# A change to a kernel

A Trainium2 kernel in raw Bass. Each change is traced through the code before it is run; then its result is given, and at the end why.

## The inputs

From the reference program:

~~~python
kernel_name = 'mk_macaron_d1_jaxref_r4_8deaf8'
~~~

The reference program's inputs, by name, type and shape:

~~~text
L0_attn_h: float32 [2, 2048, 256]
L0_attn_down_w: float32 [64, 256]
L0_attn_up_w: float32 [256, 64]
L0_attn_conv_w: float32 [3, 64, 4]
L0_attn_conv_b: float32 [3, 64]
L0_attn_Wr_w: float32 [3, 64, 64]
L0_attn_Wr_b: float32 [3, 64]
L0_attn_Wi_w: float32 [3, 64, 64]
L0_attn_Wi_b: float32 [3, 64]
L0_attn_log_a: float32 [3, 64]
L0_attn_out_w: float32 [3, 64, 64]
L0_attn_norm_w: float32 [3, 64]
L0_ffn_Wr: float32 [256, 8]
L0_ffn_br: float32 [8]
L0_ffn_ln_g: float32 [256]
L0_ffn_ln_b: float32 [256]
L0_ffn_W1: float32 [8, 256, 1024]
L0_ffn_b1: float32 [8, 1024]
L0_ffn_W2: float32 [8, 1024, 256]
L0_ffn_b2: float32 [8, 256]
~~~

## The kernel

This version passes the check below. Parts that the changes do not touch are left out, as marked.

~~~python
from contextlib import ExitStack, nullcontext
import concourse.bass as bass
from concourse import mybir
ALU = mybir.AluOpType
ACT = mybir.ActivationFunctionType
F32 = mybir.dt.float32
BF16 = mybir.dt.bfloat16
I32 = mybir.dt.int32
AX = mybir.AxisListType
ds = bass.ds
P = 128
LN_EPS = 1e-5
RMS_EPS = 1e-6
LOG1P_TERMS = 8
SUB = 24
LN_POW = [984, 1272, 1657, 1969]
LN_WIDE = [1008, 1297, 1681, 1971]
LN_LOGITS = [4080, 5161, 6816, 8377]
LN_KEEP_LOGITS = [1032, 1276, 1705, 2114]
DOWN = [4081, 5162, 6817, 8378]
KEEP_DOWN = [1033, 1278, 1707, 2115]
LN_MOMENTS = [[984, 985], [1272, 1273], [1656, 1657], [1968, 1969]]
LN_TRANSPOSE = [[3984, 4032], [5112, 5136], [6624, 6672], [8232, 8256]]
LN_KEEP = [[984, 1008], [1273, 1275], [1657, 1704], [2042, 2112]]
UP = [[5664, 5736], [7392, 7680], [8736, 8856], [10368, 10440]]
ADD = [[1417, 1440], [1850, 1874], [2209, 2211], [2593, 2616]]
SPREAD = [[4082, 5163, 6818, 8424], [4608, 5810, 7682, 9168], [5160, 6528, 8233, 9840]]
RESCALE = [[1009, 1299, 1729, 2093], [1152, 1444, 1875, 2280], [1296, 1612, 2064, 2429]]
TAP = [[1034, 1321, 1752, 2117], [1176, 1465, 1924, 2282], [1277, 1656, 2043, 2472]]
CONVOLVE = [[1032, 1344, 1752, 2137], [1153, 1464, 1877, 2304], [1298, 1680, 2066, 2472]]
GATES = [[4224, 5496, 7104, 8641], [4776, 5976, 7684, 9312], [5208, 6819, 8376, 10008]]
TANH = [[1056, 1368, 1800, 2161], [1177, 1512, 1925, 2328], [1320, 1706, 2113, 2496]]
GATE_INPUT = [[1080, 1392, 1800, 2210], [1224, 1512, 1970, 2352], [1320, 1728, 2092, 2520]]
ROOT = [[1080, 1417, 1920, 2232], [1224, 1536, 1968, 2376], [1344, 1753, 2116, 2544]]
SCAN = [[1104, 1418, 1848, 2256], [1248, 1560, 2016, 2400], [1368, 1776, 2136, 2544]]
PROJECT = [[4512, 5760, 7440, 9072], [5088, 6336, 8160, 9672], [5568, 7200, 8640, 10296]]
SQUARES = [[1128, 1440, 1922, 2280], [1272, 1608, 2040, 2424], [1369, 1801, 2160, 2592]]
NORMS = [[4560, 5808, 7681, 9120], [5113, 6480, 8208, 9792], [5616, 7248, 8688, 10344]]
RMS_ROOT = [[1129, 1464, 1923, 2281], [1274, 1609, 2041, 2448], [1416, 1921, 2162, 2593]]
INVERSE = [[1128, 1442, 1873, 2259], [1274, 1610, 2042, 2427], [1416, 1849, 2208, 2592]]
R_POW = [[None, None, 0, 72], [1464, 1968, 2280, 2640]]
R_CHOOSE = [[None, None, 48, 97], [1488, 1972, 2328, 2688]]
R_EXP = [[None, None, 72, 120], [1513, 2016, 2329, 2736]]
R_RANKS = [[None, None, 264, 552], [6096, 8088, 9408, 10968]]
R_PLACE = [[None, None, 72, 120], [1536, 2040, 2376, 2736]]
R_COUNTS = [[None, None, 408, 648], [6264, 8209, 9600, 11040]]
R_KEEP_COUNTS = [[None, None, 96, 144], [1561, 2041, 2401, 2760]]
# ... lines 48 to 51 left out
R_TURN_LOGITS = [[None, None, None, 216], [5809, 7683, 9024, 10536]]
R_MOMENTS = [[[None, None], [None, None], [None, None], [1, 49]], [[1441, 1443], [1872, 1876], [2257, 2258], [2594,
    2617]]]
R_SCATTER = [[[None, None, None, None], [None, None, None, None], [73, 120, 168, 216], [264, 312, 360, 408]],
    [[1560, 1608, 1656, 1704], [2040, 2088, 2136, 2160], [2376, 2424, 2472, 2520], [2760, 2808, 2856, 2904]]]
TABLE_PARTS = [[[None, None, None, None, None, None], [168, 216, 217, 264, 265, None]], [[1584, 1608, 1609, 1611,
    1613, 1704], [2065, 2088, 2089, 2090, 2091, 2112], [2424, 2425, 2426, 2428, 2430, 2496], [2761, 2784, 2785,
    2786, 2787, None]]]
LAYER_COLUMNS = 0
EXP_LOG_A = 0
LOG_SIGMOID = 2
def macaron_block(nc, h, down_w, up_w, conv_w, conv_b, gate_r_w, gate_r_b, gate_i_w, gate_i_b, log_a, out_w, norm_w,
                  router_w, router_b, ln_g, ln_b, w1_in, b1_in, w2_in, b2_in, out):
    NB, L, D = h.shape
    NT = NB * L // P
    NC = 4
    HC = NC // 2
    TPC = L // NC // P
    CH = L // NC
    KD = D // P
    E = router_w.shape[1]
    F = w1_in.shape[2]
    FC = F // P
    NL, DO = conv_b.shape
    T = NB * L
    NTH = NT // 2
    TH = T // 2
    FFNS = 2
    REGION = T + P
    PART = E * (P - 1)
    FULL = -(-(TH - PART) // P)
    EARLY = ((FULL,), (4, 9, 8))
    UPTO = ((1, NC - 1), tuple(range(NC)))
    FIRST = [[sum(e[:s]) for s in range(len(e) + 1)] for e in EARLY]
    TAKEN = (P * FULL, T - T // NC - PART)
    LAST = [(T - t + PART) // P for t in TAKEN]
    FIXED = (NT, NT)
    SLOTS = [FIRST[p][-1] + LAST[p] for p in range(FFNS)]
    COUNT = [list(e) + [LAST[p]] for p, e in enumerate(EARLY)]
    WITH = (FULL + E, (TH + PART) // P, (T - T // NC + PART) // P)
    PLACE = [[i + sum(b <= i for b in FIRST[0][1:]) for i in range(SLOTS[0])]]
    PLACE.append([PLACE[0][-1] + 1 + i + sum(b <= i for b in FIRST[1]) for i in range(SLOTS[1])])
    ENTRIES = max(map(max, COUNT))
    TABLES = [(p, s) for p in range(FFNS) for s in range(len(COUNT[p]))]
    EAGER = 4
    LATER = E - EAGER
    W1S = 3
    WE = KD * F
    C_MEAN, C_RS, C_GATE, C_ID = D, D + 1, D + 2, D + 3
    RW = D + 4
    RING = 5
    NJ = NB * TPC
# ... lines 104 to 108 left out
    routed = [nc.dram_tensor(f"routed_rows{f}", [E * REGION, RW], F32, kind="Internal").ap() for f in range(FFNS)]
    x_mid = nc.dram_tensor("x_middle", [T, D], F32, kind="Internal").ap()
    with ExitStack() as ctx:
        def sb(name, shape, dt=F32):
            return ctx.enter_context(nc.sbuf_tensor(name, shape, dt))
        def sem(name):
            return ctx.enter_context(nc.semaphore(name))
        def sems(name, n):
            return [sem(f"{name}{i}") for i in range(n)]
        bank = [ctx.enter_context(nc.psum_tensor(f"bank{i}", [P, 512], F32)) for i in range(8)]
# ... lines 119 to 122 left out
        rows_bcj = rows[:, :].rearrange("p (b c j w) -> p b c j w", b=NB, c=NC, j=TPC)
        ident = sb("ident", [P, P])
        wr = sb("wr", [P, KD * E])
        WC = P // (NB * KD)
# ... lines 127 to 133 left out
        NV = E * FC + 2 * KD + 5 * NL
        vec = sb("vec", [P, NV])
        V_G, V_B = E * FC, E * FC + KD
        V_CB, V_RB, V_IB, V_LA, V_NW = (E * FC + 2 * KD + i * NL for i in range(5))
        U_CB, U_RB, U_IB, U_LS, U_NW, NU = 4, 5, 6, 7, 8, 9
# ... lines 139 to 158 left out
        LARGE = NC * E * ENTRIES
# ... lines 160 to 163 left out
        NS = TPC * NB
        rms_s = sb("rms_s", [P, HC * NS])
        rms_i = sb("rms_i", [P, HC * NS])
        RAW_D = 3 * NL * P
# ... lines 168 to 210 left out
        SEG = max(max(COUNT[0][0] * 3, COUNT[1][-1], 2 * max(EARLY[1])) * E, LATER * COUNT[0][0])
# ... lines 212 to 230 left out
        res = [[sb(f"res{i}_{s}", [P, D]) for s in range(2)] for i in range(2)]
        b_in = [bank[0][:, s * D:(s + 1) * D] for s in range(2)]
        b_hid = [bank[1], bank[2]]
        b_out = [bank[3][:, s * D:(s + 1) * D] for s in range(2)]
        bk = [[bank[4], bank[5]], [bank[6], bank[7]]]
        s_par = sem("params_loaded")
        s_rt = sem("router_weights_loaded")
# ... lines 238 to 304 left out
        N_PAR = 24
        block = ctx.enter_context(nc.Block())
        def tile_of(c, b, j, lo, n):
            return rows[:, (b * NC * TPC + c * TPC + j) * RW + lo:(b * NC * TPC + c * TPC + j) * RW + lo + n]
        def column_of(c, col):
            return rows_bcj[:, :, c, :, col]
        def tables_at(p, s):
            return TABLES.index((p, s)) + 1
        def slots_used(eng, p):
            eng.wait_ge(s_tab, tables_at(p, len(COUNT[p]) - 1))
            return eng.value_load(tab_used[p][0:1, 0:1], min_val=FIXED[p], max_val=SLOTS[p])
        def routed_sem(p, c):
            return s_sc[p][c // HC] if p == 0 else s_sc[p][c]
        def turn(l, c):
            return c // HC * NL + l + 1
        def expert_of(eng, p, i):
            return eng.value_load(tab_b[p][0:1, i:i + 1], min_val=0, max_val=(E - 1) * FC)
        def has_tile(eng, used, p, i):
            return nullcontext() if i < FIXED[p] else eng.If(used > i)
        @block.sync
        def _(sp):
            def second_weights(e):
                sp.dma_start(w2[:, e * WE:(e + 1) * WE].rearrange("p (c d) -> p c d", c=FC),
                             w2_rows[e * F:(e + 1) * F, :].rearrange("(c p) d -> p c d", p=P)).then_inc(s_w, 16)
            def load_parameters():
                n_par = [0]
                def load(dst, src):
                    sp.dma_start(dst, src).then_inc(s_par, 16)
                    n_par[0] += 1
                    if n_par[0] % 6 == 0:
                        second_weights(n_par[0] // 6 - 1)
# ... lines 336 to 353 left out
            def load_x(stage, c, sequences=range(NB)):
                src = x_in if stage == 0 else x_mid
                for b in sequences:
                    t0 = (b * NC + c) * TPC
                    sp.dma_start(rows_t[:, t0:t0 + TPC, 0:D],
                                 src[t0 * P:(t0 + TPC) * P, :].rearrange("(j p) d -> p j d", p=P)
                                 ).then_inc(s_x[stage][c * NB + b], 16)
            def empty_rows(r):
                sp.dma_start(routed[r].rearrange("(e q) w -> q e w", e=E)[0:P, :, :],
                             fill[:, None, :].to_broadcast([P, E, RW])).then_inc(s_fill[r], 16)
            def second_weights_by_use(k):
                eb = sp.value_load(later[0:1, k:k + 1], min_val=EAGER * FC, max_val=(E - 1) * FC)
                sp.dma_start(w2[:, ds(eb * (WE // FC), WE)].rearrange("p (c d) -> p c d", c=FC),
                             w2_rows[ds(eb * (F // FC), F), :].rearrange("(c p) d -> p c d", p=P)).then_inc(s_wl[k], 16)
            def slot_rows(p, i):
                row = sp.value_load(tab_row[p][0:1, i:i + 1], min_val=0, max_val=E * REGION - P)
                if i >= RING:
                    sp.wait_ge(m_s[p][i % RING], i // RING * 16)
                sp.dma_start(pay[p][i % RING][:, :], routed[p][ds(row, P), :]).then_inc(m_pay[p][i % RING], 16)
            def slot_weights(p, i):
                eb = expert_of(sp, p, i)
                if i >= W1S:
                    sp.wait_ge(m_h[p], 2 * (i - W1S) + 2)
                sp.dma_start(w1[i % W1S][:, :].rearrange("p (k f) -> p k f", k=KD),
                             w1_rows[ds(eb * (D // FC), D), :].rearrange("(k p) f -> p k f", p=P)
                             ).then_inc(m_w[p][i % W1S], 16)
            def next_weights(p, i):
                if i in FIRST[p]:
                    sp.wait_ge(s_tab, tables_at(p, FIRST[p].index(i)))
                slot_weights(p, i)
            def next_rows(p, i):
                if i in FIRST[p]:
# ... lines 386 to 388 left out
                    sp.wait_ge(s_tab, tables_at(p, s))
                    for c in range(UPTO[p][s - 1] + 1 if s else 0, UPTO[p][s] + 1):
                        of_sem = NTH * 16 if p == 0 else NJ * 16
                        sp.wait_ge(routed_sem(p, c), of_sem)
                    if i:
# ... lines 394 to 399 left out
            def results_stored(p, used):
                for k in range(RING):
                    sp.wait_ge(m_s[p][k], 16 * len(range(k, used, RING)))
            def first_pass():
                n = SLOTS[0]
                for i in range(n):
                    if i + W1S == FIXED[0]:
                        used = slots_used(sp, 0)
                    if i + W1S < n:
                        with has_tile(sp, used if i + W1S >= FIXED[0] else None, 0, i + W1S):
                            next_weights(0, i + W1S)
                    if i + RING - 1 < n:
                        with has_tile(sp, used if i + W1S >= FIXED[0] else None, 0, i + RING - 3):
                            next_rows(0, i + RING - 1)
                    if i + 2 < LATER:
                        second_weights_by_use(i + 2)
                    if i == 3:
                        empty_rows(0)
                    if i == FIRST[0][1]:
                        empty_rows(1)
                    if i in WITH:
                        for j in range(i - RING, i):
                            with has_tile(sp, used if i + W1S >= FIXED[0] else None, 0, j):
                                sp.wait_ge(m_s[0][j % RING], j // RING * 16 + 16)
                        load_x(1, WITH.index(i))
            def between_passes():
                used = slots_used(sp, 0)
                for i in range(EARLY[1][0]):
                    next_rows(1, i)
                for u in range(FIXED[0], SLOTS[0] + 1):
                    with sp.If(used == u):
                        for i in range(W1S):
                            last = max(j for j in range(u) if j % W1S == i)
                            sp.wait_ge(m_h[0], 2 * last + 2)
                            next_weights(1, i)
                        results_stored(0, u)
                load_x(1, NC - 1)
            def last_pass():
                n = SLOTS[1]
                for i in range(FIXED[1] - W1S):
                    next_weights(1, i + W1S)
                    next_rows(1, i + RING - 1)
                used = slots_used(sp, 1)
                def tail(i):
                    with sp.If(used == i):
                        results_stored(1, i)
                    if i < n:
                        with sp.If(used > i):
                            next_weights(1, i)
                            if i + 2 < n:
                                next_rows(1, i + 2)
                            tail(i + 1)
                next_rows(1, FIXED[1] + 1)
                tail(FIXED[1])
# ... lines 454 to 477 left out
        def _(pool):
            g = nc.gpsimd
            g.memset(ident[:, :], 0.0)
            pool.drain()
            g.affine_select(out=ident[:, :], in_=ident[:, :], compare_op=ALU.not_equal, fill=1.0, base=0,
                            pattern=[[-1, P]], channel_multiplier=1).then_inc(s_c1, 1)
            g.memset(tri_f[:, :], 1.0)
# ... lines 485 to 511 left out
            def powers(m, c):
                pool.wait_ge(s_mv[m], c + 1)
                k = m > 0 and m == LN
                n = NJ if k else 2 * NJ
                g.tensor_tensor(inv_std[k][c % 2][:, 0:n], var_eps[k][c % 2][:, 0:n], minus_half[:, 0:n], ALU.pow
                                ).then_inc(s_pow[m], 1)
            def route(f, c, part):
                pool.wait_ge(s_ds[f], c + 1)
                for k in range(2 * part, 2 * part + 2):
                    t = (k // TPC * NC + c) * TPC + k % TPC
                    g.indirect_dma_start(
                        out=routed[f], out_offset=bass.IndirectOffsetOnAxis(ap=dest[:, t:t + 1], axis=0),
                        in_=rows[:, t * RW:(t + 1) * RW], in_offset=None,
                        bounds_check=E * REGION - 1, oob_is_err=False).then_inc(routed_sem(f, c), 16)
            last_token = pool.to_reg(T - 1)
            def store(p, i):
                pool.wait_ge(m_r[p], i + 1)
                g.indirect_dma_start(
                    out=x_out if p else x_mid,
                    out_offset=bass.IndirectOffsetOnAxis(ap=pay[p][i % RING][:, C_ID:C_ID + 1].bitcast(I32), axis=0),
                    in_=res[p][i % 2][:, :], in_offset=None, bounds_check=last_token, oob_is_err=False
                ).then_inc(m_s[p][i % RING], 16)
            def beside(at):
                for k in range(SUB * at, SUB * (at + 1)):
                    for c in range(NC):
                        if k == LN_POW[c]:
                            powers(LN, c)
                        for f, m in ((0, R1), (1, R2)):
                            if k == R_POW[f][c]:
                                powers(m, c)
                            for part in range(NJ // 2):
                                if k == R_SCATTER[f][c][part]:
                                    route(f, c, part)
            def half_through(p, i):
                pool.wait_ge(m_h[p], i * 2 + 1)
            def first_pass():
                n = SLOTS[0]
                for i in range(n + 2):
                    if i in FIRST[0][1:]:
                        beside(2 * (PLACE[0][i] - 1))
                    if i == FIXED[0]:
                        used = slots_used(pool, 0)
                    if i >= 2:
                        with has_tile(pool, used if i >= FIXED[0] else None, 0, i - 2):
                            store(0, i - 2)
                    if i < n:
                        beside(2 * PLACE[0][i])
                        with has_tile(pool, used if i >= FIXED[0] else None, 0, i):
                            half_through(0, i)
                        beside(2 * PLACE[0][i] + 1)
            def last_pass():
                n = SLOTS[1]
                for i in range(FIXED[1]):
                    if i in FIRST[1]:
                        beside(2 * (PLACE[1][i] - 1))
                    if i >= 2:
                        store(1, i - 2)
                    beside(2 * PLACE[1][i])
                    half_through(1, i)
                    beside(2 * PLACE[1][i] + 1)
                used = slots_used(pool, 1)
                def tail(i):
                    with pool.If(used == i):
                        store(1, i - 2)
                        store(1, i - 1)
                    if i < n:
                        with pool.If(used > i):
                            store(1, i - 2)
                            tail(i + 1)
                tail(FIXED[1])
# ... lines 582 to 591 left out
        def _(dve):
# ... lines 593 to 602 left out
            for n in range(NB * KD):
                last = v.tensor_copy(pick[n * WC:n * WC + E, n // KD * E:n // KD * E + E], ident[n * WC:n * WC + E, n * WC:n * WC + E])
            last.then_inc(s_c2, 1)
            dve.wait_ge(s_c1, 3)
            def moments(m, c, part):
                k = int(m == LN)
                mvs, ve = mv[k][c % 2], var_eps[k][c % 2]
                if m != R2:
                    dve.wait_ge(s_x[m][c * NB + part], 16)
                    tiles = [(part, j) for j in range(TPC)]
                else:
                    tiles = [(b, 2 * part + j) for j in range(2) for b in range(NB)]
                dve.drain()
# ... lines 616 to 629 left out
            def wide(c):
                dve.wait_ge(s_pow[LN], c + 1)
                if c >= HC:
                    dve.wait_ge(r_y[c % 2], turn(NL - 1, c - HC))
                    dve.drain()
                rs = inv_std[1][c % 2][:, 0:NJ].rearrange("p (b j) -> p j b", b=NB)
                v.tensor_copy(r_a_b[c % 2].rearrange("p (j b n) -> p j b n", b=NB, n=DO),
                              rs[:, :, :, None].to_broadcast([P, TPC, NB, DO])).then_inc(r_si[c % 2], 1)
            def centre_down():
                dve.wait_ge(s_par, 16 * N_PAR)
                raw = rec[0:DO, RAW_D:RAW_D + D]
                v.tensor_reduce(mean_d[0:DO, 0:1], raw, AX.X, ALU.add)
                dve.drain()
                v.scalar_tensor_tensor(out=raw, in0=mean_d[0:DO, 0:1].to_broadcast([DO, D]), scalar=-1.0 / D, in1=raw,
                                       op0=ALU.mult, op1=ALU.add).then_inc(s_dnc, 1)
            def centre_router():
                dve.wait_ge(s_rt, 16)
                dve.wait_ge(s_wrc, 1)
                v.scalar_tensor_tensor(out=wr_c[:, :].rearrange("p (k w) -> p k w", k=KD)[:, :, 0:E],
                                       in0=bank[3][:, None, 0:E].to_broadcast([P, KD, E]), scalar=-1.0 / D,
                                       in1=wr[:, :].rearrange("p (k e) -> p k e", k=KD), op0=ALU.mult, op1=ALU.add
                                       ).then_inc(s_wrk, 1)
            def jx(a):
                return a[:, :].rearrange("p (j e) -> p j e", e=E)
            def per_e(a):
                return a[:, None, :].to_broadcast([P, NJ, E])
            def per_j(a):
                return a[:, :, None].to_broadcast([P, NJ, E])
# ... lines 658 to 712 left out
            def keep_counts(f, c):
                dve.wait_ge(s_cnt[f], c + 1)
                v.tensor_copy(cnt_c[:, c, :], bk[c % 2][0][:, 2 * NJ * E:2 * NJ * E + E]).then_inc(s_kept[f], 1)
                dve.drain()
            def tables(f, s, part):
                n, upto = COUNT[f][s], UPTO[f][s]
                last = s + 1 == len(COUNT[f])
                c0 = 0 if f == 0 else upto
                classes = upto + 1 - c0
                kinds = classes + (1 if f and not last else 0)
                m = kinds * E
                i0 = FIRST[f][s]
                rw, tb, of = (t[f][:, i0:i0 + n] for t in (tab_row, tab_b, tab_off))
                large = m * n > SEG
                bs = (beyond_l if large else beyond_s)[:, 0:n * (m - 1)].rearrange("p (t e) -> p t e", e=m - 1)
                jp = (jump_l if large else jump_s)[:, 0:n * (m - 1)].rearrange("p (t e) -> p t e", e=m - 1)
                def by_kind(a):
                    return a[:, 0:m].rearrange("p (k e) -> p k e", e=E)
                def for_kinds(a):
                    return a[:, None, :].to_broadcast([P, kinds, E])
                if part == 0:
                    if s == 0:
                        v.memset(done[:, :], 0.0)
                        v.tensor_copy(row_done[:, :], e_base[:, :])
                        dve.drain()
                    left = (classes - 1 if not last else classes) * E
                    whole = slice(left, left + E)
                    if not last:
# ... lines 741 to 855 left out
            def layer_columns():
                dve.wait_ge(s_tpe, 1)
                v.tensor_copy(lay_l[:, :, U_CB], vec[:, V_CB:V_CB + NL])
                v.tensor_copy(lay_l[:, :, U_NW], vec[:, V_NW:V_NW + NL])
                v.tensor_scalar(lay_l[:, :, U_RB], vec[:, V_RB:V_RB + NL], 0.5, None, ALU.mult)
                v.tensor_scalar(lay_l[:, :, U_IB], vec[:, V_IB:V_IB + NL], 0.5, None, ALU.mult)
                v.scalar_tensor_tensor(out=a0, in0=la, scalar=-1.0, in1=la, op0=ALU.mult, op1=ALU.max).then_inc(s_absla, 1)
# ... lines 863 to 882 left out
            def unit(l, u):
                return lay[:, l * NU + u:l * NU + u + 1]
            def convolve(l, c):
                cc = c % 2
                seq = seq_b[cc]
                if c == 0:
                    v.memset(seq[:, 0:3], 0.0)
                else:
                    v.tensor_copy(seq[:, 0:3], past_cols[:, l * 3:l * 3 + 3])
                dve.wait_ge(r_c0[c % 2], turn(l, c))
# ... lines 893 to 900 left out
            def gate_input(l, c):
                cc = c % 2
                dve.wait_ge(r_t[c % 2], turn(l, c))
                v.scalar_tensor_tensor(out=r_ti_b[cc], in0=r_ti_b[cc], scalar=1.0, in1=r_x_b[cc], op0=ALU.add, op1=ALU.mult)
                dve.drain()
                dve.wait_ge(r_ti[c % 2], turn(l, c))
                v.tensor_scalar(r_x_b[cc], r_a_b[cc], 1.0, 0.0, ALU.subtract, ALU.min)
                dve.drain()
                v.scalar_tensor_tensor(out=r_x_b[cc], in0=r_a_b[cc], scalar=1.0, in1=r_x_b[cc], op0=ALU.add, op1=ALU.mult
                                       ).then_inc(r_q[c % 2], 1)
            def scan(l, c):
                cc = c % 2
                dve.wait_ge(r_gt[c % 2], turn(l, c))
                v.tensor_tensor(r_x_b[cc], r_x_b[cc], r_ti_b[cc], ALU.mult)
                dve.drain()
                prev = 0.0 if c == 0 else state[:, l:l + 1]
                v.tensor_tensor_scan(r_a_b[cc], r_a_b[cc], r_x_b[cc], prev, ALU.mult, ALU.add).then_inc(r_h[c % 2], 1)
                dve.drain()
                v.tensor_copy(state[:, l:l + 1], r_a_b[cc][:, CH - 1:CH])
            def inverse(l, c):
                cc = c % 2
                dve.wait_ge(r_sr[c % 2], turn(l, c))
                one = slice(cc * NS, (cc + 1) * NS)
                v.reciprocal(rms_i[:, one], rms_s[:, one])
                dve.drain()
                if l == NL - 1:
                    return
                v.tensor_copy(r_a_b[cc].rearrange("p (g n) -> p g n", n=DO), rms_i[:, one, None].to_broadcast([P, NS, DO])
                              ).then_inc(r_si[c % 2], 1)
            def rescale(l, c):
                cc = c % 2
                dve.wait_ge(r_rb[c % 2], turn(l, c))
                if l == 0:
                    dve.wait_ge(s_seq, c + 1)
                v.tensor_tensor(seq_b[cc][:, 3:3 + CH], r_ti_b[cc], bk[cc][0][:, :], ALU.mult).then_inc(r_xx[c % 2], 1)
            def add_recurrence(c, hh):
                cc = c % 2
                dve.wait_ge(s_up, c * 2 + hh + 1)
                for j in range(2):
                    for b in range(NB):
                        r = tile_of(c, b, 2 * hh + j, 0, D)
                        f = cc * NS + (2 * hh + j) * NB + b
                        last = v.scalar_tensor_tensor(out=r, in0=bk[cc][b][:, j * D:(j + 1) * D], scalar=rms_i[:, f:f + 1],
                                                      in1=r, op0=ALU.mult, op1=ALU.add)
                last.then_inc(s_add, 1)
# ... lines 946 to 984 left out
            def norm(p, i):
                dve.wait_ge(m_pay[p][i % RING], i // RING * 16 + 16)
                if i >= 2:
                    dve.wait_ge(m_xt[p], i - 1)
                a = pay[p][i % RING]
                v.tensor_scalar(mn[p][i % 2][:, :], a[:, 0:D], a[:, C_MEAN:C_MEAN + 1], a[:, C_RS:C_RS + 1],
                                ALU.subtract, ALU.mult).then_inc(m_xn[p], 1)
                token = a[:, C_ID:C_ID + 1].bitcast(I32)
                v.tensor_tensor(token, token, tab_off[p][:, i:i + 1], ALU.add)
            def activate(p, i):
                eb = expert_of(dve, p, i)
                dve.wait_ge(m_h[p], i * 2 + 2)
                for c in range(FC // 2, FC):
                    last = v.tensor_scalar(act_t[i % 2][:, c * P:(c + 1) * P], b_hid[1][:, c % 4 * P:(c % 4 + 1) * P],
                                           vec[:, ds(eb + c, 1)], 0.0, ALU.add, ALU.max)
                last.then_inc(m_a[p], 1)
# ... lines 1001 to 1013 left out
            def begin_stage(p, i):
                if i >= 2:
                    finish(p, i - 2)
                beside(2 * (PLACE[p][i] - 1))
                norm(p, i)
                norm(p, i + 1)
            def next_norm(p, i):
                if i < SLOTS[p] and i not in FIRST[p] and i - 1 not in FIRST[p]:
                    norm(p, i)
            def next_finish(p, i):
                if i >= 0 and i + 1 not in FIRST[p][1:]:
                    finish(p, i)
            def slot_in_front(p, i):
                if i in FIRST[p][1:]:
                    finish(p, i - 1)
                else:
                    next_finish(p, i - 2)
            def first_pass():
                n = SLOTS[0]
                for i in range(n + 2):
                    if i in FIRST[0][1:]:
                        begin_stage(0, i)
                    if i < FIXED[0]:
                        slot_in_front(0, i)
                        next_norm(0, i + 2)
                        beside(2 * PLACE[0][i])
                        activate(0, i)
                        beside(2 * PLACE[0][i] + 1)
                        continue
                    if i == FIXED[0]:
                        used = slots_used(dve, 0)
                    with has_tile(dve, used, 0, i - 2):
                        finish(0, i - 2)
                    if i < n:
                        if i + 2 < n:
                            with dve.If(used > i):
                                norm(0, i + 2)
                        beside(2 * PLACE[0][i])
                        with dve.If(used > i):
                            activate(0, i)
                        beside(2 * PLACE[0][i] + 1)
            def last_pass():
                n = SLOTS[1]
                for i in range(FIXED[1]):
                    if i in FIRST[1]:
                        begin_stage(1, i)
                    slot_in_front(1, i)
                    next_norm(1, i + 2)
                    beside(2 * PLACE[1][i])
                    activate(1, i)
                    beside(2 * PLACE[1][i] + 1)
                used = slots_used(dve, 1)
                def tail(i):
                    with dve.If(used == i):
                        finish(1, i - 2)
                        finish(1, i - 1)
                    if i < n:
                        with dve.If(used > i):
                            finish(1, i - 2)
                            next_norm(1, i + 2)
                            activate(1, i)
                            tail(i + 1)
                tail(FIXED[1])
# ... lines 1077 to 1100 left out
        def _(act):
            a = nc.scalar
            def parameters():
                act.wait_ge(s_tp, 1)
                a.activation(vec[:, :], bank[0][:, 0:NV], ACT.Copy).then_inc(s_tpe, 1)
                for m in range(3):
                    a.activation(rec_t[:, m * NL * P:(m + 1) * NL * P], bank[1 + m][:, 0:NL * P], ACT.Copy)
                a.activation(down_t[:, :], bank[0][:, P:P + KD * DO], ACT.Copy)
                a.activation(up_t[:, :], bank[0][:, 2 * P:2 * P + D], ACT.Copy)
                for b in range(NB):
                    last = a.activation(up_r[b * DO:(b + 1) * DO, b * E:(b + 1) * E],
                                        bank[1][b * DO:(b + 1) * DO, NL * P:NL * P + E], ACT.Copy)
                last.then_inc(s_tpe, 1)
            def exp_log_a():
                act.wait_ge(s_absla, 1)
                a.activation(logs[:, 8:8 + NL], logs[:, 0:NL], ACT.Exp, scale=-1.0).then_inc(s_expla, 1)
            def keep(m, c, part):
                for n in range(2 * part, 2 * part + 2):
                    act.wait_ge(s_tr[m], c * 4 + n + 1)
                    if n == 0 and (m, c) != (R1, 0):
                        if c == 0:
                            act.wait_ge(s_lg[R1], NC)
                        else:
                            act.wait_ge(s_lg[m], c)
                            if m == LN:
                                act.wait_ge(s_dn, c)
                    a.activation(xn_t[:, n // KD, n % KD, :], bk[c % 2][n % 2][:, :], ACT.Copy).then_inc(s_te[m], 1)
            def keep_logits(m, c):
                act.wait_ge(s_lg[m], c + 1)
                if c >= HC:
                    act.wait_ge(s_ls[m], c - 1)
                elif m == LN:
                    act.wait_ge(s_ls[R1], NC - HC + c + 1)
                a.activation(lg_t[c % 2][:, :], bk[c % 2][0][:, :], ACT.Copy).then_inc(s_lk[m], 1)
            def exponentials(f, c):
                act.wait_ge(s_ex[f], c + 1)
                a.activation(expo[c % 2][:, :], below[c % 2][:, :], ACT.Exp).then_inc(s_exd[f], 1)
            def keep_down(c):
                act.wait_ge(s_dn, c + 1)
                if c >= HC:
                    act.wait_ge(s_ls[1], c - 1)
                a.activation(r_ti_b[c % 2], bk[c % 2][1][:, :], ACT.Copy).then_inc(s_seq, 1)
            def unit(l, u):
                return lay[:, l * NU + u:l * NU + u + 1]
            def tap(l, c):
                act.wait_ge(r_xx[c % 2], turn(l, c))
                if (l, c) == (0, 0):
                    act.wait_ge(s_lsd, 1)
                a.activation(r_x_b[c % 2], seq_b[c % 2][:, 3:3 + CH], ACT.Identity, scale=unit(l, 3), bias=unit(l, U_CB)
                             ).then_inc(r_c0[c % 2], 1)
            def gates(l, c):
                cc = c % 2
                act.wait_ge(r_g[c % 2], turn(l, c))
                for b in range(NB):
                    o = NB - 1 - b
                    last = a.activation(r_ti_b[cc][b * DO:(b + 1) * DO, :], bk[cc][1][o * DO:(o + 1) * DO, :], ACT.Tanh,
                                        scale=0.5, bias=unit(l, U_IB)[o * DO:(o + 1) * DO, :])
                last.then_inc(r_t[c % 2], 1)
                a.activation(r_a_b[cc], bk[cc][0][:, :], ACT.Tanh, scale=0.5, bias=unit(l, U_RB))
                act.drain()
                a.activation(r_a_b[cc], r_a_b[cc], ACT.Exp, scale=unit(l, U_LS), bias=unit(l, U_LS)).then_inc(r_ti[c % 2], 1)
            def root(l, c):
                act.wait_ge(r_q[c % 2], turn(l, c))
                a.activation(r_x_b[c % 2], r_x_b[c % 2], ACT.Sqrt, scale=-0.25).then_inc(r_gt[c % 2], 1)
            def squares(l, c):
                cc = c % 2
                act.wait_ge(r_y[c % 2], turn(l, c))
                a.activation(r_x_b[cc], bk[cc][0][:, :], ACT.Square)
                a.activation(r_ti_b[cc], bk[cc][0][:, :], ACT.Copy, scale=unit(l, U_NW)).then_inc(r_yk[c % 2], 1)
            def rms_root(l, c):
                cc = c % 2
                act.wait_ge(r_ss[c % 2], turn(l, c))
                a.activation(rms_s[:, cc * NS:(cc + 1) * NS], bk[cc][1][:, 0:NS], ACT.Sqrt, scale=1.0 / DO,
                             bias=eps_rms[:, :]).then_inc(r_sr[c % 2], 1)
# ... lines 1175 to 1204 left out
            def affine(p, i):
                act.wait_ge(m_xt[p], i + 1)
                for k in range(KD):
                    last = a.activation(mn_t[p][i % 2][:, k * P:(k + 1) * P], b_in[i % 2][:, k * P:(k + 1) * P],
                                        ACT.Identity, scale=vec[:, V_G + k:V_G + k + 1], bias=vec[:, V_B + k:V_B + k + 1])
                last.then_inc(m_xk[p], 1)
            def activate(p, i):
                eb = expert_of(act, p, i)
                act.wait_ge(m_h[p], i * 2 + 1)
                if i >= 2:
                    act.wait_ge(m_y[p], i - 1)
                for c in range(FC // 2):
                    last = a.activation(act_t[i % 2][:, c * P:(c + 1) * P], b_hid[0][:, c * P:(c + 1) * P], ACT.Relu,
                                        bias=vec[:, ds(eb + c, 1)])
                last.then_inc(m_b[p], 1)
            def begin_stage(p, i):
                beside(2 * (PLACE[p][i] - 1))
                act.wait_ge(s_tab, tables_at(p, FIRST[p].index(i)))
                affine(p, i)
            def next_affine(p, i):
                if i < SLOTS[p] and i not in FIRST[p]:
                    affine(p, i)
            def first_pass():
                n = SLOTS[0]
                for i in range(n):
                    if i in FIRST[0][1:]:
                        begin_stage(0, i)
                    if i == FIXED[0]:
                        used = slots_used(act, 0)
                    if i < FIXED[0]:
                        next_affine(0, i + 1)
                        beside(2 * PLACE[0][i])
                        activate(0, i)
                    else:
                        with act.If(used > i):
                            next_affine(0, i + 1)
                            activate(0, i)
                    beside(2 * PLACE[0][i] + 1)
            def last_pass():
                n = SLOTS[1]
                for i in range(FIXED[1]):
                    if i in FIRST[1]:
                        begin_stage(1, i)
                    next_affine(1, i + 1)
                    beside(2 * PLACE[1][i])
                    activate(1, i)
                    beside(2 * PLACE[1][i] + 1)
                used = slots_used(act, 1)
                def tail(i):
                    if i < n:
                        with act.If(used > i):
                            next_affine(1, i + 1)
                            activate(1, i)
                            tail(i + 1)
                tail(FIXED[1])
            for part in range(2):
                keep(R1, 0, part)
            keep_logits(R1, 0)
            for part in range(2):
                keep(R1, 1, part)
            exponentials(0, 0)
            keep_logits(R1, 1)
            exponentials(0, 1)
            keep(R1, 2, 0)
            keep(R1, 2, 1)
            parameters()
            keep_logits(R1, 2)
            act.wait_ge(s_tab, 1)
            affine(0, 0)
            first_pass()
            last_pass()
        @block.tensor
        def _(pe):
            t = nc.tensor
            def parameters():
                pe.wait_ge(s_par, 16 * N_PAR)
                for k in range(KD):
                    t.matmul(bank[1][:, NL * P:NL * P + E], rec[:, RAW_D + D + k * P:RAW_D + D + (k + 1) * P],
                             wr_c[:, k * WC:k * WC + E], start=k == 0, stop=k == KD - 1)
                t.transpose(bank[0][:, 0:NV], vec_rows, ident[0:NV, 0:NV])
                for m in range(3):
                    for l in range(NL):
                        o = (m * NL + l) * P
                        t.transpose(bank[1 + m][:, l * P:(l + 1) * P], rec[:, o:o + P], ident[:, :])
                pe.wait_ge(s_dnc, 1)
                for k in range(KD):
                    t.transpose(bank[0][:, P + k * DO:P + (k + 1) * DO], rec[0:DO, RAW_D + k * P:RAW_D + (k + 1) * P],
                                ident[0:DO, 0:DO])
                for k in range(KD):
                    last = t.transpose(bank[0][:, 2 * P + k * P:2 * P + (k + 1) * P],
                                       rec[:, RAW_D + D + k * P:RAW_D + D + (k + 1) * P], ident[:, :])
                last.then_inc(s_tp, 1)
            def transposes(m, c, part):
                cc = c % 2
                pe.wait_ge(s_x[m][c * NB + part], 16)
                if part == 0:
                    if c >= HC:
                        pe.wait_ge(s_kept[m], c - 1)
                    elif m == LN:
                        pe.wait_ge(s_kept[R1], NC - HC + c + 1)
                for n in range(2 * part, 2 * part + 2):
                    if n >= 2:
                        pe.wait_ge(s_te[m], c * 4 + n - 1)
                    b, k = n // KD, n % KD
                    for j in range(TPC):
                        last = t.transpose(bk[cc][n % 2][:, j * P:(j + 1) * P], tile_of(c, b, j, k * P, P), ident[:, :])
                    last.then_inc(s_tr[m], 1)
            def router_sums():
                pe.wait_ge(s_rt, 16)
                for k in range(KD):
                    last = t.matmul(bank[3][:, 0:E], ones_f, wr[:, k * E:(k + 1) * E], start=k == 0, stop=k == KD - 1)
                last.then_inc(s_wrc, 1)
            def logits(m, c):
                pe.wait_ge(s_te[m], c * 4 + 4)
                for b in range(NB):
                    for k in range(KD):
                        n = b * KD + k
                        last = t.matmul(bk[c % 2][0][n * WC:(n + 1) * WC, :], wr_c[:, k * WC:(k + 1) * WC], xn_t[:, b, k, :],
                                        start=True, stop=True)
                last.then_inc(s_lg[m], 1)
            def turn_logits(f, c):
                cc = c % 2
                pe.wait_ge(s_lk[f], c + 1)
                if f:
                    pe.wait_ge(s_add, c * 2 + 2)
                o = bk[cc][1][:, 0:NJ * E].rearrange("p (b j e) -> p b j e", b=NB, j=TPC)
                for j in range(TPC):
                    last = t.matmul(o[:, :, j, :], lg_t[cc][:, j * P:(j + 1) * P],
                                    pick[:, :].rearrange("p (b e) -> p b e", b=NB), start=True, stop=True)
                if f:
                    for j in range(TPC):
                        last = t.matmul(bk[cc][1][:, NJ * E + j * NB * E:NJ * E + (j + 1) * NB * E],
                                        r_ti_b[cc][:, j * P:(j + 1) * P], up_r[:, :], start=True, stop=True)
                last.then_inc(s_ls[f], 1)
            def ranks(f, c):
                pe.wait_ge(s_oh[f], c + 1)
                o3 = bk[c % 2][0][:, NJ * E:2 * NJ * E].rearrange("p (e j) -> p e j", e=E)
                t.matmul(o3, tri[:, :], onehot, start=True, stop=False)
                t.matmul(o3, ones[:, :], sums_t[:, :, 0:NJ], start=False, stop=True).then_inc(s_rk[f], 1)
            def counts(f, c):
                pe.wait_ge(s_seen[f], c + 1)
                o = bk[c % 2][0][:, 2 * NJ * E:2 * NJ * E + E]
                t.matmul(o.rearrange("p (e o) -> p e o", o=1), ones[:, :], seen, start=True, stop=True).then_inc(s_cnt[f], 1)
            def down(c):
                pe.wait_ge(s_te[LN], c * 4 + 4)
                for k in range(KD):
                    for b in range(NB):
                        last = t.matmul(bk[c % 2][1][b * DO:(b + 1) * DO, :], down_t[:, k * DO:(k + 1) * DO],
                                        xn_t[:, b, k, :], start=k == 0, stop=k == KD - 1)
                last.then_inc(s_dn, 1)
            def gates(l, c):
                pe.wait_ge(r_xc[c % 2], turn(l, c))
                for m, b in ((1, 0), (1, 1), (0, 0), (0, 1)):
                    o = (m * NL + l) * P + b * DO
                    to = (b + m) % NB
                    last = t.matmul(bk[c % 2][m][to * DO:(to + 1) * DO, :], rec_t[b * DO:(b + 1) * DO, o:o + DO],
                                    r_x_b[c % 2][b * DO:(b + 1) * DO, :], start=True, stop=True)
                last.then_inc(r_g[c % 2], 1)
            def project(l, c):
                pe.wait_ge(r_h[c % 2], turn(l, c))
                o = (2 * NL + l) * P
                t.matmul(bk[c % 2][0][:, :], rec_t[:, o:o + P], r_a_b[c % 2], start=True, stop=True).then_inc(r_y[c % 2], 1)
            def norms(l, c):
                pe.wait_ge(r_yk[c % 2], turn(l, c))
                for j in range(TPC):
                    last = t.matmul(bk[c % 2][1][:, j * NB:(j + 1) * NB], r_x_b[c % 2][:, j * P:(j + 1) * P], half_sel[:, :],
                                    start=True, stop=True)
                last.then_inc(r_ss[c % 2], 1)
            def spread(l, c):
                pe.wait_ge(r_si[c % 2], turn(l, c))
                if l == 0:
                    pe.wait_ge(s_lk[LN], c + 1)
                for j in range(TPC):
                    last = t.transpose(bk[c % 2][0][:, j * P:(j + 1) * P], r_a_b[c % 2][:, j * P:(j + 1) * P], ident[:, :])
                last.then_inc(r_rb[c % 2], 1)
            def up(c, hh):
                pe.wait_ge(r_sr[c % 2], turn(NL - 1, c))
                if hh:
                    pe.wait_ge(s_add, c * 2 + 1)
                for j in range(2):
                    jj = 2 * hh + j
                    for b in range(NB):
                        last = t.matmul(bk[c % 2][b][:, j * D:(j + 1) * D],
                                        r_ti_b[c % 2][b * DO:(b + 1) * DO, jj * P:(jj + 1) * P],
                                        up_t[b * DO:(b + 1) * DO, :], start=True, stop=True)
                last.then_inc(s_up, 1)
            def beside(at):
                for k in range(SUB * at, SUB * (at + 1)):
                    for c in range(NC):
                        for part in range(2):
                            if k == LN_TRANSPOSE[c][part]:
                                transposes(LN, c, part)
                            if k == UP[c][part]:
                                up(c, part)
                            if c == NC - 1 and k == R1_TRANSPOSE[part]:
                                transposes(R1, c, part)
                        if c == NC - 1 and k == R1_LOGITS:
                            logits(R1, c)
                        if k == LN_LOGITS[c]:
                            logits(LN, c)
                        if k == DOWN[c]:
                            down(c)
                        for l in range(NL):
                            if k == SPREAD[l][c]:
                                spread(l, c)
                            if k == GATES[l][c]:
                                gates(l, c)
                            if k == PROJECT[l][c]:
                                project(l, c)
                            if k == NORMS[l][c]:
                                norms(l, c)
                        for f in range(FFNS):
                            if k == R_TURN_LOGITS[f][c]:
                                turn_logits(f, c)
                            if k == R_RANKS[f][c]:
                                ranks(f, c)
                            if k == R_COUNTS[f][c]:
                                counts(f, c)
            def in_motion(n):
                for _ in range(n):
                    t.matmul(b_hid[1][:, 0:P], ident[:, :], ident[:, :], start=True, stop=True)
            def turn_input(p, i):
                pe.wait_ge(m_xn[p], i + 1)
                if i:
                    pe.wait_ge(m_xk[p], i)
                for k in range(KD):
                    last = t.transpose(b_in[i % 2][:, k * P:(k + 1) * P], mn[p][i % 2][:, k * P:(k + 1) * P], ident[:, :])
                last.then_inc(m_xt[p], 1)
            def first_product(p, i, q):
                half = q // 2
                if q == 0:
                    pe.wait_ge(m_xk[p], i + 1)
                    pe.wait_ge(m_w[p][i % W1S], i // W1S * 16 + 16)
                if q % 2 == 0 and i:
                    pe.wait_ge(m_a[p] if half else m_b[p], i)
                for c in range(q * 2, q * 2 + 2):
                    for k in range(KD):
                        last = t.matmul(b_hid[half][:, c % 4 * P:(c % 4 + 1) * P],
                                        w1[i % W1S][:, k * F + c * P:k * F + (c + 1) * P],
                                        mn_t[p][i % 2][:, k * P:(k + 1) * P], start=k == 0, stop=k == KD - 1)
                if q % 2:
                    last.then_inc(m_h[p], 1)
            def second_product(p, i, q, eb):
                if q == 0:
                    pe.wait_ge(m_b[p], i + 1)
                    pe.wait_ge(m_a[p], i + 1)
                    if i:
                        pe.wait_ge(m_yk[p], i)
                for c in range(q * 2, q * 2 + 2):
                    last = t.matmul(b_out[i % 2], act_t[i % 2][:, c * P:(c + 1) * P],
                                    w2[:, ds(eb * (WE // FC) + c * D, D)], start=c == 0, stop=c == FC - 1)
                if q == 3:
                    last.then_inc(m_y[p], 1)
            def second_expert(p, i):
                if p == 0 and i < LATER:
                    if i == 0:
                        pe.wait_ge(s_w, 16 * EAGER)
                    pe.wait_ge(s_wl[i], 16)
                return expert_of(pe, p, i)
            def second_products(p, i):
                eb = second_expert(p, i)
                for q in range(4):
                    second_product(p, i, q, eb)
            def begin_stage(p, i):
                beside(8 * (PLACE[p][i] - 1))
                if i == 0:
                    pe.wait_ge(s_tab, tables_at(p, 0))
                    turn_input(p, i)
                else:
                    eb = second_expert(p, i - 1)
                    for q in range(4):
                        if q == 2:
                            pe.wait_ge(s_tab, tables_at(p, FIRST[p].index(i)))
                            turn_input(p, i)
                        second_product(p, i - 1, q, eb)
                        beside(8 * (PLACE[p][i] - 1) + 1 + q)
            def next_input(p, i):
                if i < SLOTS[p] and i not in FIRST[p]:
                    turn_input(p, i)
            def fixed_slot(p, i):
                if i in FIRST[p] and (p, i) != (0, 0):
                    begin_stage(p, i)
                next_input(p, i + 1)
                for q in range(4):
                    first_product(p, i, q)
                    beside(8 * PLACE[p][i] + q)
                if i in FIRST[p]:
                    for q in range(4, 8):
                        beside(8 * PLACE[p][i] + q)
                    return
                eb = second_expert(p, i - 1)
                for q in range(4):
                    second_product(p, i - 1, q, eb)
                    beside(8 * PLACE[p][i] + 4 + q)
            def first_pass():
                n = SLOTS[0]
                for i in range(FIXED[0]):
                    fixed_slot(0, i)
                used = slots_used(pe, 0)
                for i in range(FIXED[0], n + 1):
                    if i < n:
                        for h in range(2):
                            with pe.If(used > i):
                                if h == 0:
                                    next_input(0, i + 1)
                                for q in (2 * h, 2 * h + 1):
                                    first_product(0, i, q)
                            for q in (2 * h, 2 * h + 1):
                                beside(8 * PLACE[0][i] + q)
                    for h in range(2):
                        with has_tile(pe, used, 0, i - 1):
                            eb = second_expert(0, i - 1)
                            for q in (2 * h, 2 * h + 1):
                                second_product(0, i - 1, q, eb)
                        if i < n:
                            for q in (4 + 2 * h, 5 + 2 * h):
                                beside(8 * PLACE[0][i] + q)
            def last_pass():
                n = SLOTS[1]
                for i in range(FIXED[1]):
                    fixed_slot(1, i)
                used = slots_used(pe, 1)
                def tail(i):
                    with pe.If(used == i):
                        second_products(1, i - 1)
                    if i < n:
                        with pe.If(used > i):
                            next_input(1, i + 1)
                            for q in range(4):
                                first_product(1, i, q)
                            second_products(1, i - 1)
                            tail(i + 1)
                tail(FIXED[1])
            pe.wait_ge(s_c1, 1)
            in_motion(7)
            for part in range(2):
                transposes(R1, 0, part)
            pe.wait_ge(s_c2, 1)
            router_sums()
            pe.wait_ge(s_wrk, 1)
            logits(R1, 0)
            transposes(R1, 1, 0)
            turn_logits(0, 0)
            transposes(R1, 1, 1)
            logits(R1, 1)
            ranks(0, 0)
            turn_logits(0, 1)
            counts(0, 0)
            ranks(0, 1)
            transposes(R1, 2, 0)
            counts(0, 1)
            transposes(R1, 2, 1)
            parameters()
            logits(R1, 2)
            turn_logits(0, 2)
            pe.wait_ge(s_tpe, 2)
            pe.wait_ge(s_tab, 1)
            in_motion(4)
            turn_input(0, 0)
            first_pass()
            last_pass()
_INS = ["L0_attn_h", "L0_attn_down_w", "L0_attn_up_w", "L0_attn_conv_w", "L0_attn_conv_b", "L0_attn_Wr_w",
        "L0_attn_Wr_b", "L0_attn_Wi_w", "L0_attn_Wi_b", "L0_attn_log_a", "L0_attn_out_w", "L0_attn_norm_w",
        "L0_ffn_Wr", "L0_ffn_br", "L0_ffn_ln_g", "L0_ffn_ln_b", "L0_ffn_W1", "L0_ffn_b1", "L0_ffn_W2", "L0_ffn_b2"]
def kernel(**inputs):
    import numpy as _np
    import concourse.bacc as _bacc
    from concourse import mybir as _mybir
    from concourse.bass_utils import run_bass_kernel_spmd as _run
    nc = _bacc.Bacc("TRN2", target_bir_lowering=False, num_devices=1)
    arrays, args = {}, []
    for name in _INS:
        a = _np.ascontiguousarray(inputs[name])
        arrays[f"in_{name}"] = a
        args.append(nc.dram_tensor(f"in_{name}", a.shape, _mybir.dt.from_np(a.dtype), kind="ExternalInput").ap())
    x = arrays["in_L0_attn_h"]
    args.append(nc.dram_tensor("out_x", x.shape, _mybir.dt.from_np(x.dtype), kind="ExternalOutput").ap())
    macaron_block(nc, *args)
    return _run(nc, [arrays], core_ids=[0]).results[0]["out_x"]
~~~

## The check

Each version is built for the chip and then run in the instruction-level simulator with its race detector on. The run must end, and the outputs must be finite and agree with the reference within bounds. A version can fail by a data race, a semaphore race, a deadlock, NaN or inf, wrong values, a read of memory that it has not written, or a refusal by the build. The simulator fills memory that was never written with NaN and refuses most reads of bytes that still belong to an earlier tile.

## Change 1, to the kernel above

~~~diff
--- before.py
+++ after.py
@@ -1420,9 +1420,9 @@
                                 ranks(f, c)
                             if k == R_COUNTS[f][c]:
                                 counts(f, c)
-            def in_motion(n):
+            def in_motion(n, bank=None):
                 for _ in range(n):
-                    t.matmul(b_hid[1][:, 0:P], ident[:, :], ident[:, :], start=True, stop=True)
+                    t.matmul((b_hid[1] if bank is None else bank)[:, 0:P], ident[:, :], ident[:, :], start=True, stop=True)
             def turn_input(p, i):
                 pe.wait_ge(m_xn[p], i + 1)
                 if i:
@@ -1556,11 +1556,11 @@
             transposes(R1, 2, 1)
             parameters()
             logits(R1, 2)
-            turn_logits(0, 2)
+            in_motion(30, bank[4])
             pe.wait_ge(s_tpe, 2)
             pe.wait_ge(s_tab, 1)
-            in_motion(4)
             turn_input(0, 0)
+            turn_logits(0, 2)
             first_pass()
             last_pass()
 _INS = ["L0_attn_h", "L0_attn_down_w", "L0_attn_up_w", "L0_attn_conv_w", "L0_attn_conv_b", "L0_attn_Wr_w",
~~~

### Trace

1. The diff, in order.
 - Hunk 1: `in_motion(n, bank=None)` gains a target argument. It writes columns 0:P (128) of the tensor passed, or of `b_hid[1]` (bank 2) by default. The operands stay `ident` twice.
 - Hunk 2a: `turn_logits(0, 2)` no longer follows `logits(R1, 2)`; it now comes after `turn_input(0, 0)`. It reads `lg_t[0]`, writes bank 5, waits on `s_lk[0]` and increments `s_ls[0]`.
 - Hunk 2b: `in_motion(30, bank[4])` takes its old place, before `pe.wait_ge(s_tpe, 2)`.
 - Hunk 2c: `in_motion(4)` after `pe.wait_ge(s_tab, 1)` goes away.

2. Hunk 1, legality. Inside the function the parameter `bank` shadows the list, and the call passes `bank[4]`, a [128, 512] F32 PSUM tensor. `[:, 0:P]` is 128 fp32 columns, 512 bytes, inside one 2 KiB bank. `ident` is a 128 by 128 F32 SBUF tile, written before `s_c1` reaches 1, and PE has waited for that. The earlier call `in_motion(7)` still takes bank 2. Nothing here is refused or unwritten.

3. Hunk 2a, could the later `turn_logits(0, 2)` deadlock? PE now meets `s_tab >= 1` and `m_xn[0] >= 1` before it. `tables_at(0, 0)` is 1, and `UPTO[0][0]` is 1, so the first table takes chunks 0 and 1 only. Their `turn_logits`, `ranks` and `counts` all precede on PE. Sync's rows for slot 0 come from chunks 0 and 1 as well. The chunk 2 choice sits at `R_CHOOSE[0][2] = 48`, inside slot 0's `beside`. The DVE start-up sequence is left out, so its exact order cannot be read; the printed lines give no cycle.

4. Waits inside the moved call. `pe.wait_ge(s_lk[f], c + 1)` is `s_lk[R1] >= 3`, met by ACT's `keep_logits(R1, 2)`. That one waits for `s_lg[R1] >= 3` and, with c = 2 >= HC = 2, for `s_ls[R1] >= 1`. The latter comes from `turn_logits(0, 0)`, long issued. On PE the next chunk 2 user, `ranks(0, 2)` at 264, still comes later. The move itself closes, but it takes away a wait that had stood directly after `logits(R1, 2)`: the only PE wait for ACT to have copied chunk 2's logits now comes after the new matmuls.

5. Hunk 2b, who else holds bank 4? `bk = [[bank[4], bank[5]], [bank[6], bank[7]]]`, so for c = 2, `bk[0][0]` is bank 4. `logits(R1, 2)` writes `bk[c % 2][0][n * WC:(n + 1) * WC, :]`, which is bank 4, all 512 columns, for n = 0..3. Its last matmul has `then_inc(s_lg[m], 1)`, the third increment.

6. The reader: ACT's `keep_logits(R1, 2)` runs `a.activation(lg_t[c % 2][:, :], bk[c % 2][0][:, :], ACT.Copy)`, that is, bank 4 in full into `lg_t[0]`. It may start once `s_lg[R1]` is 3.

7. Is there an order between that read and the 30 matmuls? On PE the sequence is `logits(R1, 2)`, then `in_motion(30, bank[4])`, whose loop body holds no wait. The first matmul writes `bank[4][:, 0:128]` right behind the increment, the fifteenth and thirtieth the same bytes. PE's next waits, `s_tpe >= 2` and `s_tab >= 1`, follow all thirty and so cannot guard them. On ACT's side nothing waits for these matmuls, which increment no semaphore. Could an earlier wait cover it? `s_te`, waited on inside `logits`, reaches its value in `keep(R1, 2, 1)`, before ACT's `parameters()` and `keep_logits`. So no edge exists in either direction.

8. Effect. The write and read overlap on columns 0:128 of bank 4, in every quadrant. The Trainium skill's PSUM page says that a TensorE write and a ScalarE access to one bank and quadrant at once raise `PSUM_COLLISION`, with no arbitration. Apart from timing, if the matmuls land first, the router logits of j = 0 become identity rows, so routing for those tokens would also be wrong. The missing ordering exists on every schedule.

9. Hunk 2c: dropping `in_motion(4)` removes writes to bank 2 only. `s_tpe >= 2` and `s_tab >= 1` remain before `turn_input(0, 0)`, which writes bank 0 after ACT's copies. This closes.

10. Weighing. The unordered PE write against ACT's read of bank 4 is certain from the code. Wrong logits would follow in the values but come behind the race detector. A deadlock from the move has no support in the printed lines. The forecast is a data race in bank 4 between `in_motion(30, bank[4])` and `keep_logits(R1, 2)`.

Verdict before the run: it fails with a data race (chance of passing: 3 in 100).

### Result

The version failed with a data race.

~~~text
PsumBankConflict: PSUM bank conflict (core 0): Activation READ(bank4) and the earlier PE WRITE(bank4) both use PSUM bank 4, partitions 0-31, and nothing orders them: the earlier instruction is PE instruction #109 and engine Activation is only synchronized with PE instructions through #99.
Prior Instruction I-15391 :  PE Matmult out=[dt.float32@bank4_set:[[512, 128], [1, 128]]] in=[dt.float32@ident_set:[[128, 128], [1, 128]], dt.float32@ident_set:[[128, 128], [1, 128]]] start_tensor_calc=True stop_tensor_calc=True tile_size=(128, 128) tile_position=(0, 0) 
Current Instruction I-11567 : ACT Activation wait:S[logits0]>=1 out=[dt.float32@lg_t0_set:[[512, 128], [1, 512]]] in=[dt.float32@bank4_set:[[512, 128], [1, 512]], 0, 1, 0] func=ActivationFunctionType.Copy  update:S[logits_kept0]++1
~~~

## Trying a fix

Steps 5 to 7 found this. PE #109 is the tenth matmul of `in_motion(30, bank[4])`; #99 ends `logits(R1, 2)`; Activation's bank 4 read into `lg_t0` is `keep_logits(R1, 2)`, its printed wait likely `s_ls`. Bank 5 is idle until the moved `turn_logits(0, 2)`.

~~~diff
--- before.py
+++ after.py
@@ -1557,5 +1557,5 @@
             parameters()
             logits(R1, 2)
-            in_motion(30, bank[4])
+            in_motion(30, bank[5])
             pe.wait_ge(s_tpe, 2)
             pe.wait_ge(s_tab, 1)
~~~

`logits(R1, 2)` waits for `s_te[R1]` to reach 12, so ACT has already copied chunk 2's transposes out of bank 5. PE then overwrites it in queue order with `turn_logits(0, 2)`, whose matmuls all have `start=True`, before `s_ls[0]` reaches 3. No tile or semaphore is added. The left-out DVE start-up could still need the moved `turn_logits` earlier and deadlock, but chunk 2's choice stands at 48, so a pass is likely. Chance of passing: 88 in 100.

The patched version passed the check.

The run confirms that with the filler matmuls in bank 5 the race is gone, and that the moved `turn_logits(0, 2)` brings no deadlock; the patched version was not run on a chip. The patch cures the fault, adds no order and gives up no part of the change. With the filler left in bank 4, waiting on `s_lk[0]` for 3 ahead of the thirty matmuls would also serve, since it orders them after ACT's read. The `s_ls` reading and the deadlock doubt rested on left-out lines.

## Why change 1 failed

The deciding rule is the Trainium skill's PSUM page: engines are kept apart by bank × quadrant, and the hardware does not arbitrate. The check applies it. Before the change, `turn_logits(0, 2)` stood there; it writes bank 5 and waits on `s_lk[0]` for 3, so PE left bank 4 alone until ACT had read it. A chip could be harmed: collision, or identity values in place of logits (not run).

The trace in hindsight. Step 7 decided it: no wait sits between `logits(R1, 2)` and the thirty matmuls, and the waits on `s_tpe` and `s_tab` come after them.

Step 3 is false in "inside slot 0's `beside`": on DVE slot 0 runs `beside(0)` and `beside(1)`, ticks 0 to 47 if DVE's left-out `beside` has the `SUB * at` ranges printed for Pool and PE, so 48 falls at `beside(2)`, past slot 0. It did not bear on the finding.

Step 3 also rested on DVE's left-out start-up. The patched version keeps the moved `turn_logits(0, 2)` and passes, which settles the deadlock doubt in the simulator. The overwritten logits of step 8 cannot arise in the patched version, whose filler matmuls leave bank 4 alone.

To carry over. When matmuls are added, or a call that held a semaphore wait is moved behind them, check which other engine still accesses the bank they write, and whether a wait, direct or through a chain of waits, orders that access against the first of them.
